# A change to a kernel

A Trainium2 kernel in raw Bass. Each change is traced through the code before it is run; then its result is given, and at the end why.

## The inputs

From the reference program:

~~~python
kernel_name = 'mk_metaformer_d2_conv_nchw128_r2_895375'
~~~

The reference program's inputs, by name, type and shape:

~~~text
x: float32 [8, 64, 112, 112]
L0_conv_wq: float32 [32, 64]
L0_conv_wk: float32 [32, 64]
L0_conv_wv: float32 [32, 64]
L0_conv_wo: float32 [64, 32]
L0_conv_bn_gamma: float32 [64]
L0_conv_bn_beta: float32 [64]
L0_conv_bn_mean: float32 [64]
L0_conv_bn_var: float32 [64]
L0_ffn_router_w: float32 [64, 8]
L0_ffn_router_b: float32 [8]
L0_ffn_expert_w: float32 [8, 64, 64]
L0_ffn_expert_b: float32 [8, 64]
L1_conv_pos: float32 [1, 64, 8, 8]
L1_conv_W_in: float32 [64, 256]
L1_conv_conv_w: float32 [128, 4]
L1_conv_conv_b: float32 [128]
L1_conv_W_xproj: float32 [128, 36]
L1_conv_W_dt: float32 [4, 128]
L1_conv_b_dt: float32 [128]
L1_conv_A_log: float32 [128, 16]
L1_conv_Dp: float32 [128]
L1_conv_W_out: float32 [128, 64]
L1_ffn_gate_w: float32 [32, 64]
L1_ffn_gate_b: float32 [32]
L1_ffn_weight1: float32 [32, 65, 256]
L1_ffn_weight2: float32 [32, 257, 64]
~~~

## The kernel

This version passes the check below. Parts that the changes do not touch are left out, as marked.

~~~python
from contextlib import ExitStack
import concourse.bass as bass
from concourse import mybir
F32 = mybir.dt.float32
BF16 = mybir.dt.bfloat16
U32 = mybir.dt.uint32
ALU = mybir.AluOpType
ACT = mybir.ActivationFunctionType
AX = mybir.AxisListType
P = 128
C = 64
WIN = 7
# ... lines 13 to 15 left out
WS = 8
ST = WS * WS
CONV = 4
NS = 16
RK = 4
DI = 128
EC = 32
HID = 256
TOPK = 8
BANK = 512
# ... lines 26 to 32 left out
RC = 8
# ... lines 34 to 37 left out
def program(nc, x, wq, wk, wv, wo, gamma, beta, mean, var, router_w, router_b, expert_w, expert_b,
            pos, w_in, conv_w, conv_b, w_xproj, w_dt, b_dt, a_log, d_skip, w_out,
            gate_w, gate_b, weight1, weight2, out, x2, x3, logits, tokens):
    B, _, H, W = x.shape
    HW = H * W
    NP = B // 2
    TA = WIN * W
    NWA = W // WIN
    SA = H // WIN
    TB = WS * W
# ... lines 48 to 55 left out
    with ExitStack() as top:
        def sbuf(name, shape, dt=F32, on=top):
            return on.enter_context(nc.sbuf_tensor(name, shape, dt))
        def psum(name, shape, dt=F32, on=top):
            return on.enter_context(nc.psum_tensor(name, shape, dt))
# ... lines 61 to 88 left out
        w_z = sbuf("w_z", [P, 2, DI])
        w_conv = sbuf("w_conv", [P, 2, CONV, DI])
        conv_bias = sbuf("conv_bias", [P, 1])
# ... lines 92 to 94 left out
        w_dt_full = sbuf("w_dt_full", [P, DI])
        dt_bias = sbuf("dt_bias", [P, 1])
        decay = sbuf("decay", [P, 4, 4])
        spread = sbuf("spread", [P, 4, P])
        w_bc = sbuf("w_bc", [P, 4, 2 * NS])
        rows_bc = sbuf("rows_bc", [P, 8, P], BF16)
        fold = sbuf("fold", [P, 32])
        skip = sbuf("skip", [P, P])
# ... lines 103 to 106 left out
        eps_bn = sbuf("eps_bn", [P, 1])
        eps_6 = sbuf("eps_6", [P, 1])
        one_col = sbuf("one_col", [P, 1])
        with ExitStack() as st:
# ... lines 111 to 117 left out
            rest = sbuf("rest", [48, P], on=st)
# ... lines 119 to 253 left out
        def phase_a():
            HALF = SA // SLOTS
            with ExitStack() as st:
                def sb(name, shape, dt=F32):
                    return [sbuf(f"{name}{i}", shape, dt, st) for i in range(SLOTS)]
                xt = sb("a_x", [P, TA])
                sq = sb("a_sq", [P, TA])
# ... lines 261 to 281 left out
                def sems(name, turn=1):
                    return new_sems("a_" + name, SLOTS, turn)
                pads_zero = new_sem("a_pads")
                x_loaded, stored = sems("loaded", 16), sems("stored", 16)
                xc_ready, sq_ready, var_ready, ln_ready, rstd_ready = (sems(n) for n in ("xc", "sq", "var", "ln", "rstd"))
# ... lines 287 to 291 left out
                xc2_ready, sq2_ready, var2_ready, ln2_ready, rstd2_ready, xn_ready = (
# ... lines 293 to 295 left out
                gate_ready, xg_ready, moe_ready = (sems(n, NE) for n in ("gate", "xg", "moe"))
# ... lines 297 to 302 left out
                with nc.Block() as block:
# ... lines 304 to 364 left out
                    def _(dve):
                        v = nc.vector
                        dve.wait_ge(pads_zero, 2 * SLOTS)
                        with dve.Fori(1, NP * HALF + 1) as it:
# ... lines 369 to 406 left out
                            bias = b_router[0:W, :].unsqueeze(1).broadcast_to(shape)
# ... lines 408 to 411 left out
                            def rows(t):
# ... lines 413 to 491 left out
                    def _(pe):
                        mm = nc.tensor.matmul
                        pe.wait_ge(pads_zero, 2 * SLOTS)
                        def strip(dst, weight, src):
                            for a, b in banks(TA):
                                last = mm(dst[:, a:b], weight, src[:, a:b], start=True, stop=True)
                            return last
                        with pe.Fori(1, NP * HALF + 1) as it:
# ... lines 500 to 578 left out
                            for s in range(SLOTS):
                                for n in range(3):
                                    for a, b in banks(TA):
                                        last = mm(pa[s][:, a:b], b_exp3[:, n, :], gt[s][:, a:b], start=False, stop=(n == 2))
                                last.then_inc(acc_ready[s], 1)
# ... lines 584 to 599 stand in the diff
                    c = ahead.index(name)
                elif core == 0 and kind == FIRST:
                    c = len(ahead) + first_turn.index((0, name))
                elif core >= 1 and kind == LAST:
# ... lines 604 to 611 stand in the diff
                def ring(name, n):
                    return [sb(f"{name}{i}", [P, TB]) for i in range(n)]
                def sem(name, turn=1):
                    return new_sem("b_" + name, turn)
                def sems(name, n=2, turn=1):
                    return [sem(f"{name}{i}", turn) for i in range(n)]
                xt = sb("x", [P, TB])
                xr = sb("xr", [P, TB])
                sq = sb("sq", [P, TB])
                xc = sb("xc", [P, TB])
                seq = sb("seq", [P, NWB, CONV - 1 + ST])
                resets = sb("resets", [P, NWB])
                x3s = sb("x3s", [P, TB])
                sq2 = sb("sq2", [P, TB])
                xl = sb("xl", [P, TB])
# ... lines 627 to 634 stand in the diff
                bt = ring("bt", 2)
                ct = ring("ct", 2)
                aa = ring("a", RA)
# ... lines 638 to 650 stand in the diff
                high_ready, mid_ready, parts_ready, skip_ready, yz_ready = (
                    sems(n) for n in ("high", "mid", "parts", "skip", "yz"))
# ... lines 653 to 658 stand in the diff
                def win(t):
                    return t[:, 0:TB].rearrange("p (r w c) -> p r w c", r=WS, c=WS)
                def seqs(t):
                    return t[:, 0:TB].rearrange("p (w r c) -> p r w c", r=WS, c=WS)
# ... lines 663 to 665 left out
                def wait_made(eng, core, name, it, kind):
                    w, c = place(core, name, it, kind)
                    eng.wait_ge(made[w], c + 2)
                    return ww[w]
                def wait_moved(eng, core, name, it, kind):
                    w, c = place(core, name, it, kind)
                    eng.wait_ge(moved[w], c + 2)
                def read(core, name, it, kind):
                    return moved[place(core, name, it, kind)[0]]
                def before(i, it, kind):
                    if i:
                        return 0, it, kind
                    return (-1, it, kind) if kind == FIRST else (1, it - 1, MIDDLE)
# ... lines 679 to 688 left out
                with nc.Block() as block:
                    @block.sync
                    def _(sp):
# ... lines 692 to 716 left out
                        sp.wait_ge(x3_stored, 16 * (N + 1))
                        sp.wait_ge(lg_stored, 16 * (N + 1))
                        sp.wait_ge(tok_stored, 32 * (N + 1))
                    @block.gpsimd
                    def _(pool):
                        def tile(t, i, it, kind):
                            s = UNIT * i + t
                            wait_block(pool, "C", t, i, it, kind)
                            pool.wait_ge(h_ready[s % RA], used(it, s, RA) + 1)
# ... lines 726 to 749 stand in the diff
                        turn(N, LAST)
                    @block.scalar
                    def _(act):
                        a = nc.scalar.activation
                        def move(core, name, it, kind, dst, func=ACT.Copy, rows=P, cols=slice(0, TB), **more):
                            w = wait_made(act, core, name, it, kind)
                            a(dst, w[0:rows, cols], func, **more).then_inc(read(core, name, it, kind), 1)
                        def move_spread(core, b, name, it, kind, i, cur):
                            if cur is not None:
                                s = UNIT * i + 12 + b
                                act.wait_ge(a_ready[s % RA], used(cur, s, RA) + 1)
                            move(core, f"{name}dt{b}", it, kind, dts[b][:])
                            if cur is not None:
                                act.wait_ge(b_ready[s % RB], used(cur, s, RB) + 1)
                            move(core, f"{name}du{b}", it, kind, dus[b][:])
                        def move_block(core, name, m, it, kind, i, cur):
                            if cur is not None:
                                s = UNIT * i + 4 * (m - 2) + 3
                                if name[-2:] in ("nB", "B1", "B2", "B3"):
                                    act.wait_ge(b_ready[s % RB], used(cur, s, RB) + 1)
                                else:
                                    act.wait_ge(hc_ready[s % RC], used(cur, s, RC) + 1)
# ... lines 772 to 812 stand in the diff
                            act.wait_ge(tok_stored, 32 * o)
# ... lines 814 to 822 stand in the diff
                                wait_spread(act, "dt", t, *here)
                                act.wait_ge(h_ready[s % RA], used(it, s, RA))
                                a(aa[s % RA][:], dts[t % 4][:], ACT.Exp,
# ... lines 826 to 878 stand in the diff
                        move_spread(-1, 2, "n", 0, FIRST, 0, None)
                        move_block(-1, "nC", 0, 0, FIRST, 0, None)
                        for i in range(2):
                            core(i, 1, FIRST)
                        with act.Fori(2, N) as it:
                            for i in range(2):
                                core(i, it, MIDDLE)
# ... lines 886 to 892 stand in the diff
                        v = nc.vector
                        def inputs(t, i, it, kind):
                            s = UNIT * i + t
                            wait_spread(dve, "du", t, i, it, kind)
                            wait_block(dve, "B", t, i, it, kind)
                            dve.wait_ge(h_ready[(s - RB) % RA], used(it, s - RB, RA) + 1)
                            v.tensor_tensor(bb[s % RB][:], dus[t % 4][:], bt[t // 4 % 2][:], ALU.mult).then_inc(b_ready[s % RB], 1)
                        def scan(s, it):
                            dve.wait_ge(a_ready[s % RA], used(it, s, RA) + 1)
                            dve.wait_ge(b_ready[s % RB], used(it, s, RB) + 1)
                            dve.wait_ge(hc_ready[(s - RA) % RC], used(it, s - RA, RC) + 1)
                            v.tensor_tensor_scan(hh[s % RA][:], aa[s % RA][:], bb[s % RB][:], 0.0,
                                                 ALU.mult, ALU.add).then_inc(h_ready[s % RA], 1)
                        def norm(core, it, kind, o, seq_free):
                            dve.wait_ge(rstd_ready, o + 1)
                            wait_moved(dve, core, "xc", it, kind)
# ... lines 909 to 939 stand in the diff
                            dve.wait_ge(xr_loaded, 16 * o + 16)
                            v.tensor_tensor(win(x3s), seqs(w), win(xr), ALU.add).then_inc(read(core, "out", it, kind), 1)
                        def final_norm(core, it, kind, o):
                            dve.wait_ge(rstd2_ready, o + 1)
# ... lines 944 to 972 stand in the diff
                            for i in range(2):
                                core(i, it, MIDDLE)
                        for i in range(2):
                            core(i, N, LAST)
# ... lines 977 to 981 left out
                    def _(pe):
                        mm = nc.tensor.matmul
                        def product(core, name, it, kind):
                            w, c = place(core, name, it, kind)
                            pe.wait_ge(moved[w], c + 1)
                            return ww[w]
                        def strip(core, name, it, kind, weight, src, rows=slice(0, P)):
                            w = product(core, name, it, kind)
                            for lo, hi in banks(TB):
                                last = mm(w[rows, lo:hi], weight, src[:, lo:hi], start=True, stop=True)
                            last.then_inc(made[place(core, name, it, kind)[0]], 1)
                        def windows(core, name, it, kind, weights, shifts):
                            w = product(core, name, it, kind)
                            for lo, hi in banks(TB):
                                for n, (weight, shift) in enumerate(zip(weights, shifts)):
                                    last = mm(w[:, lo:hi], weight, seq[:, lo // ST:hi // ST, shift:shift + ST],
                                              start=(n == 0), stop=(n == len(weights) - 1))
                            last.then_inc(made[place(core, name, it, kind)[0]], 1)
                        def norm_start(core, it, kind, o):
                            pe.wait_ge(x_loaded, 16 * o + 16)
                            strip(core, "xc", it, kind, center[:], xt)
# ... lines 1003 to 1030 stand in the diff
                                s = UNIT * i + 4 * row + b
                                pe.wait_ge(hc_ready[s % RC], used(it, s, RC) + 1)
# ... lines 1033 to 1039 stand in the diff
                            for i in range(2):
                                pe.wait_ge(yz_ready[i], o + 1)
                            w = product(core, "out", it, kind)
                            for lo, hi in banks(TB):
                                for i in range(2):
                                    last = mm(w[C * i:C * i + C, lo:hi], w_out_t[:], yz[i][:, lo:hi], start=True, stop=True)
                            last.then_inc(made[place(core, "out", it, kind)[0]], 1)
                        def final_norm_start(core, it, kind, o):
                            wait_moved(pe, core, "out", it, kind)
                            strip(core, "xc2", it, kind, center[:], x3s)
                        def final_norm_end(core, it, kind, o):
                            pe.wait_ge(sq2_ready, o + 1)
                            strip(core, "var2", it, kind, average[:], sq2)
                        def final_products(core, it, kind, o):
                            pe.wait_ge(xl_ready, o + 1)
                            strip(core, "lgp", it, kind, w_gate[:], xl, rows=slice(0, 2 * EC))
                            for name, n0, n1 in (("tok0", 0, 4), ("tok1", 4, NCH)):
                                w = product(core, name, it, kind)
                                for n in range(n0, n1):
# ... lines 1059 to 1123 stand in the diff
                        spread_block(-1, 2, "n", 0, FIRST, 0, None)
                        state_block(-1, "nC", 4, 0, FIRST, 0)
                        for i in range(2):
                            core(i, 1, FIRST)
# ... lines 1128 to 1137 left out
        def phase_c():
            IMG = min(4, B)
            R = IMG * EC
            CK = TB if HW // TB % 2 == 0 else TB // 2
            NK = HW // CK
            with ExitStack() as st:
                def sb(name, shape, dt=F32):
                    return sbuf("c_" + name, shape, dt, st)
                def sem(name, turn=0):
                    return new_sem("c_" + name, turn)
# ... lines 1148 to 1161 left out
                rows = sb("rows", [R, TOPK, C])
# ... lines 1163 to 1183 left out
                for tile in range(B // IMG):
# ... lines 1185 to 1190 left out
                    with nc.Block() as block:
# ... lines 1192 to 1283 left out
                        def _(pe):
                            mm = nc.tensor.matmul
# ... lines 1286 to 1342 left out
~~~

## The check

Each version is built for the chip and then run in the instruction-level simulator with its race detector on. The run must end, and the outputs must be finite and agree with the reference within bounds. A version can fail by a data race, a semaphore race, a deadlock, NaN or inf, wrong values, a read of memory that it has not written, or a refusal by the build. The simulator fills memory that was never written with NaN and refuses most reads of bytes that still belong to an earlier tile.

## Change 1, to the kernel above

~~~diff
--- before.py
+++ after.py
@@ -584,16 +584,19 @@
         def phase_b():
             N = NP * SB
             final = ("out", "xc2", "var2", "lgp", "tok0", "tok1")
-            ahead = ("xc", "var", "z", "conv", "pre", "xp", "ndt0", "ndu0", "ndt1", "ndu1", "nB", "ndt2", "ndu2", "nC")
-            core0 = ("dt3", "du3", "B1", "C1", "z", "conv", "B2", "C2", "out", "pre", "xc2", "var2", "xp", "B3", "C3",
+            ahead = ("xc", "var", "conv0", "conv1", "z0", "z1", "pre0", "pre1", "xp0", "xp1",
+                     "ndt0", "ndu0", "ndt1", "ndu1", "nB", "ndt2", "ndu2", "nC")
+            core0 = ("dt3", "du3", "B1", "C1", "out", "B2", "C2", "xc", "xc2", "var", "var2", "B3", "C3",
                      "lgp", "tok0", "tok1", "ndt0", "ndu0", "ndt1", "ndu1", "nB", "ndt2", "ndu2", "nC")
-            core1 = ("dt3", "du3", "xc", "B1", "C1", "var", "z", "conv", "B2", "C2", "pre", "xp", "B3", "C3",
-                     "ndt0", "ndu0", "ndt1", "ndu1", "nB", "ndt2", "ndu2", "nC")
+            core1 = ("dt3", "du3", "B1", "C1", "conv0", "conv1", "z0", "z1", "B2", "C2", "pre0", "pre1", "B3", "C3",
+                     "xp0", "xp1", "ndt0", "ndu0", "ndt1", "ndu1", "nB", "ndt2", "ndu2", "nC")
             whole = [(0, n) for n in core0] + [(1, n) for n in core1]
             first_turn = [(0, n) for n in core0 if n not in final]
-            last_turn = [(0, n) for n in core0] + [(1, n) for n in core1 if n not in ahead] + [(2, n) for n in final]
+            last_turn = ([(0, n) for n in core0 if n not in ("xc", "var")] +
+                         [(1, n) for n in core1 if n not in ahead] + [(2, n) for n in final])
             TURN = len(whole)
-            assert TURN % 2 == 0 and N >= 3
+            NW = 3
+            assert TURN % NW == 0 and N >= 3
             MIDDLE, FIRST, LAST = "middle", "first", "last"
             def place(core, name, it, kind):
                 if core == -1:
@@ -604,8 +607,8 @@
                     c = len(ahead) - len(final) + TURN * (N - 1) + last_turn.index((core, name))
                 else:
                     c = len(ahead) - len(final) - TURN + whole.index((core, name))
-                    return c % 2, it * (TURN // 2) + c // 2
-                return c % 2, c // 2
+                    return c % NW, it * (TURN // NW) + c // NW
+                return c % NW, c // NW
             with ExitStack() as st:
                 def sb(name, shape, dt=F32):
                     return sbuf("b_" + name, shape, dt, st)
@@ -627,8 +630,12 @@
                 lg = sb("lg", [2 * EC, TB])
                 tok = sb("tok", [P, TB])
                 gate = ring("gate", 2)
+                gate_next = sb("gate_next", [P, TB])
                 yz = ring("yz", 2)
-                u, dt, dtu, t1, t2, rest = (sb(n, [P, TB]) for n in ("u", "dt", "dtu", "t1", "t2", "rest"))
+                u = ring("u", 2)
+                dt = ring("dt", 2)
+                dtu = ring("dtu", 2)
+                rest = sq
                 parts = [sb(f"parts{i}", [P, TB], BF16) for i in range(2)]
                 dts = ring("dts", 4)
                 dus = ring("dus", 4)
@@ -638,13 +645,13 @@
                 bb = ring("b", RB)
                 hh = ring("h", RA)
                 hc = ring("hc", RC)
-                ww = [psum(f"b_w{i}", [P, 2 * BANK], F32, st) for i in range(2)]
-                yy = [psum(f"b_y{i}", [P, 2 * BANK], F32, st) for i in range(2)]
+                ww = [psum(f"b_w{i}", [P, 2 * BANK], F32, st) for i in range(NW)]
+                yy = psum("b_y", [P, 2 * BANK], F32, st)
                 pads_zero = sem("pads", 0)
                 x_loaded, xr_loaded, x3_stored, lg_stored = (sem(n, 16) for n in ("loaded", "xrl", "x3st", "lgst"))
                 tok_stored = sem("tokst", 32)
-                made = sems("made")
-                moved = sems("moved")
+                made = sems("made", NW)
+                moved = sems("moved", NW)
                 sq_ready, rstd_ready, xn_ready, seq_ready = (sem(n) for n in ("sq", "rstd", "xn", "seq"))
                 abs_ready, e_ready, l_ready, dt_ready, dtu_ready, reset_ready = (
                     sems(n) for n in ("abs", "e", "l", "dt", "dtu", "reset"))
@@ -653,6 +660,7 @@
                 a_ready, h_ready = (sems(n, RA, TILES // RA) for n in ("a", "h"))
                 b_ready = sems("b", RB, TILES // RB)
                 hc_ready = sems("hc", RC, TILES // RC)
+                gate1_ready = sem("gate1")
                 folded = sem("fold", 8)
                 sq2_ready, rstd2_ready, xl_ready = (sem(n) for n in ("sq2", "rstd2", "xl"))
                 nc.all_engine_barrier()
@@ -726,24 +734,23 @@
                             if t % 4 == 0:
                                 pool.wait_ge(folded, 8 * it + s // 4 - RC // 4 + 1)
                             nc.gpsimd.tensor_tensor(hc[s % RC][:], hh[s % RA][:], ct[t // 4 % 2][:], ALU.mult).then_inc(hc_ready[s % RC], 1)
-                        def products(i, o, cur):
-                            if cur is not None:
-                                wait_moved(pool, cur[0], "du3", *cur[1:])
+                        def products(i, o):
                             pool.wait_ge(dt_ready[i], o + 1)
-                            nc.gpsimd.tensor_tensor(dtu[:], dt[:], u[:], ALU.mult).then_inc(dtu_ready[i], 1)
+                            nc.gpsimd.tensor_tensor(dtu[i][:], dt[i][:], u[i][:], ALU.mult).then_inc(dtu_ready[i], 1)
                             pool.wait_ge(dtu_ready[i], o + 1)
-                            first = dt[:].rearrange("p (w t) -> p w t", t=ST)[:, :, 0]
+                            first = dt[i][:].rearrange("p (w t) -> p w t", t=ST)[:, :, 0]
                             nc.gpsimd.tensor_tensor(first, first, resets[:], ALU.add).then_inc(reset_ready[i], 1)
                         def turn(it, kind):
                             for i in range(2):
                                 for t in range(UNIT):
                                     tile(t, i, it, kind)
-                                    if t == 9 and not (i and kind == LAST):
-                                        products(1 - i, it + i, (i, it, kind))
+                                    if i and kind != LAST and t in (11, 13):
+                                        products((t - 11) // 2, it + 1)
                         nc.gpsimd.memset(seq[:], 0.0).then_inc(pads_zero, 1)
                         nc.gpsimd.memset(resets[:], RESET).then_inc(pads_zero, 1)
                         pool.wait_ge(pads_zero, 2)
-                        products(0, 1, None)
+                        for i in range(2):
+                            products(i, 1)
                         turn(1, FIRST)
                         with pool.Fori(2, N) as it:
                             turn(it, MIDDLE)
@@ -772,41 +779,46 @@
                             move(core, name, it, kind, (bt if "B" in name else ct)[m % 2][:])
                         def norm_start(core, it, kind, o):
                             act.wait_ge(seq_ready, o)
+                            act.wait_ge(parts_ready[1], o)
                             w = wait_made(act, core, "xc", it, kind)
                             a(sq[:], w[:, 0:TB], ACT.Square).then_inc(sq_ready, 1)
                             a(xc[:], w[:, 0:TB], ACT.Copy).then_inc(read(core, "xc", it, kind), 1)
-                        def norm_end(core, it, kind):
-                            move(core, "var", it, kind, sq[:], ACT.Ln, bias=eps_6[:])
-                            wait_moved(act, core, "var", it, kind)
-                            a(sq[:], sq[:], ACT.Exp, scale=-0.5).then_inc(rstd_ready, 1)
-                        def silus(core, it, kind, i, o):
-                            act.wait_ge(yz_ready[i], o)
-                            move(core, "z", it, kind, gate[i][:], ACT.Silu)
-                            act.wait_ge(skip_ready[1 - i], o + i)
-                            act.wait_ge(dtu_ready[1 - i], o + i)
-                            move(core, "conv", it, kind, u[:], ACT.Silu, bias=conv_bias[:])
-                        def softplus_start(core, it, kind, i, o):
-                            act.wait_ge(dt_ready[1 - i], o + i)
-                            w = wait_made(act, core, "pre", it, kind)
-                            a(t1[:], w[:, 0:TB], ACT.Abs, bias=dt_bias[:]).then_inc(abs_ready[i], 1)
-                            a(t2[:], w[:, 0:TB], ACT.Relu, bias=dt_bias[:]).then_inc(read(core, "pre", it, kind), 1)
-                        def softplus_exp(i, o):
-                            act.wait_ge(abs_ready[i], o + 1)
-                            a(t1[:], t1[:], ACT.Exp, scale=-1.0).then_inc(e_ready[i], 1)
-                        def softplus_ln(i, o):
-                            act.wait_ge(e_ready[i], o + 1)
-                            a(t1[:], t1[:], ACT.Ln, bias=one_col[:]).then_inc(l_ready[i], 1)
-                        def high_part(core, it, kind, i):
-                            w = wait_made(act, core, "xp", it, kind)
-                            a(parts[i][:], w[:, 0:TB], ACT.Copy).then_inc(high_ready[i], 1)
+                        def norm_ends(core, it, kind, names):
+                            steps = {"var": (sq, eps_6, rstd_ready), "var2": (sq2, eps_bn, rstd2_ready)}
+                            for name in names:
+                                move(core, name, it, kind, steps[name][0][:], ACT.Ln, bias=steps[name][1][:])
+                            for name in names:
+                                wait_moved(act, core, name, it, kind)
+                                a(steps[name][0][:], steps[name][0][:], ACT.Exp, scale=-0.5).then_inc(steps[name][2], 1)
+                        def silus(core, it, kind, o):
+                            for i in range(2):
+                                act.wait_ge(skip_ready[i], o)
+                                act.wait_ge(dtu_ready[i], o)
+                                move(core, f"conv{i}", it, kind, u[i][:], ACT.Silu, bias=conv_bias[:])
+                            act.wait_ge(yz_ready[0], o)
+                            move(core, "z0", it, kind, gate[0][:], ACT.Silu)
+                            act.wait_ge(gate1_ready, o)
+                            move(core, "z1", it, kind, gate_next[:], ACT.Silu)
+                        def softplus_start(core, it, kind, o):
+                            for i in range(2):
+                                w = wait_made(act, core, f"pre{i}", it, kind)
+                                a(dtu[i][:], w[:, 0:TB], ACT.Abs, bias=dt_bias[:]).then_inc(abs_ready[i], 1)
+                                a(dt[i][:], w[:, 0:TB], ACT.Relu, bias=dt_bias[:]).then_inc(read(core, f"pre{i}", it, kind), 1)
+                            for i in range(2):
+                                act.wait_ge(abs_ready[i], o + 1)
+                                a(dtu[i][:], dtu[i][:], ACT.Exp, scale=-1.0).then_inc(e_ready[i], 1)
+                        def softplus_end(o):
+                            for i in range(2):
+                                act.wait_ge(e_ready[i], o + 1)
+                                a(dtu[i][:], dtu[i][:], ACT.Ln, bias=one_col[:]).then_inc(l_ready[i], 1)
+                        def high_parts(core, it, kind):
+                            for i in range(2):
+                                w = wait_made(act, core, f"xp{i}", it, kind)
+                                a(parts[i][:], w[:, 0:TB], ACT.Copy).then_inc(high_ready[i], 1)
                         def final_norm_start(core, it, kind):
                             w = wait_made(act, core, "xc2", it, kind)
                             a(sq2[:], w[:, 0:TB], ACT.Square).then_inc(sq2_ready, 1)
                             a(xl[:], w[:, 0:TB], ACT.Copy).then_inc(read(core, "xc2", it, kind), 1)
-                        def final_norm_end(core, it, kind):
-                            move(core, "var2", it, kind, sq2[:], ACT.Ln, bias=eps_bn[:])
-                            wait_moved(act, core, "var2", it, kind)
-                            a(sq2[:], sq2[:], ACT.Exp, scale=-0.5).then_inc(rstd2_ready, 1)
                         def final_moves(core, it, kind, o):
                             act.wait_ge(lg_stored, 16 * o)
                             move(core, "lgp", it, kind, lg[:], ACT.Identity, rows=2 * EC, bias=b_gate[:])
@@ -814,9 +826,9 @@
                             move(core, "tok0", it, kind, tok[:, 0:BANK], cols=slice(0, BANK))
                             move(core, "tok1", it, kind, tok[:, BANK:TB], cols=slice(0, TB - BANK))
                         def core(i, it, kind):
-                            ends = kind == LAST and i == 1
-                            finals = kind != FIRST and i == 0
-                            n, o = 1 - i, it + i
+                            prepares = i == 1 and kind != LAST
+                            norms = i == 0 and kind != LAST
+                            finals = i == 0 and kind != FIRST
                             here = (i, it, kind)
                             for t in range(UNIT):
                                 s = UNIT * i + t
@@ -826,53 +838,49 @@
                                   scale=decay[:, t % 4, t // 4:t // 4 + 1]).then_inc(a_ready[s % RA], 1)
                                 if t == 0:
                                     move_spread(i, 3, "", it, kind, i - 1, it)
-                                    if i and not ends:
-                                        norm_start(i, it, kind, o)
                                 if t == 1:
                                     move_block(i, "B1", 1, it, kind, i, it)
                                 if t == 2:
                                     move_block(i, "C1", 1, it, kind, i, it)
-                                    if i and not ends:
-                                        norm_end(i, it, kind)
-                                if t == 5 and not ends:
-                                    silus(i, it, kind, n, o)
-                                if t == 6:
+                                if t == 7 and prepares:
+                                    silus(*here, it + 1)
+                                if t == 6 + i:
                                     move_block(i, "B2", 2, it, kind, i, it)
                                     move_block(i, "C2", 2, it, kind, i, it)
-                                if t == 8:
-                                    if not ends:
-                                        softplus_start(i, it, kind, n, o)
-                                    if finals:
-                                        final_norm_start(i, it, kind)
-                                    if not ends:
-                                        softplus_exp(n, o)
+                                if t == 7 and norms:
+                                    norm_start(*here, it + 1)
+                                if t == 8 and finals:
+                                    final_norm_start(*here)
+                                if t == 9 and i == 0:
+                                    norm_ends(*here, ["var"] * norms + ["var2"] * finals)
+                                if t == 9 and prepares:
+                                    softplus_start(*here, it + 1)
                                 if t == 9:
-                                    if finals:
-                                        final_norm_end(i, it, kind)
-                                    if not ends:
-                                        softplus_ln(n, o)
-                                        high_part(i, it, kind, n)
                                     move_block(i, "B3", 3, it, kind, i, it)
                                 if t == 10:
                                     move_block(i, "C3", 3, it, kind, i, it)
+                                    if prepares:
+                                        softplus_end(it + 1)
+                                        high_parts(*here)
                                 if t == 12 and finals:
-                                    final_moves(i, it, kind, it - 1)
-                                if t == 13 and not ends:
+                                    final_moves(*here, it - 1)
+                                if kind == LAST and i:
+                                    continue
+                                if t == 13:
                                     move_spread(i, 0, "n", it, kind, i, it)
-                                if t == 14 and not ends:
+                                if t == 14:
                                     move_spread(i, 1, "n", it, kind, i, it)
                                     move_block(i, "nB", 4, it, kind, i, it)
-                                if t == 15 and not ends:
+                                if t == 15:
                                     move_spread(i, 2, "n", it, kind, i, it)
                                     move_block(i, "nC", 4, it, kind, i, it)
                         here = (-1, 0, FIRST)
                         norm_start(*here, 1)
-                        norm_end(*here)
-                        silus(*here, 0, 1)
-                        softplus_start(*here, 0, 1)
-                        softplus_exp(0, 1)
-                        softplus_ln(0, 1)
-                        high_part(*here, 0)
+                        norm_ends(*here, ["var"])
+                        silus(*here, 1)
+                        softplus_start(*here, 1)
+                        softplus_end(1)
+                        high_parts(*here)
                         move_spread(-1, 0, "n", 0, FIRST, 0, None)
                         move_spread(-1, 1, "n", 0, FIRST, 0, None)
                         move_block(-1, "nB", 0, 0, FIRST, 0, None)
@@ -886,7 +894,7 @@
                         for i in range(2):
                             core(i, N, LAST)
                         final_norm_start(2, N, LAST)
-                        final_norm_end(2, N, LAST)
+                        norm_ends(2, N, LAST, ["var2"])
                         final_moves(2, N, LAST, N)
                     @block.vector
                     def _(dve):
@@ -909,31 +917,34 @@
                             v.tensor_tensor(xc[:], xc[:], sq[:], ALU.mult).then_inc(xn_ready, 1)
                             dve.wait_ge(xn_ready, o + 1)
                             if seq_free:
-                                wait_moved(dve, 0, "conv", it, kind)
+                                wait_moved(dve, before(0, it, kind)[0], "z1", *before(0, it, kind)[1:])
                             v.tensor_tensor(seq[:, :, CONV - 1:].rearrange("p w (r c) -> p r w c", c=WS), win(xc),
                                             pos_t[:].rearrange("p (r c) -> p r c", c=WS).unsqueeze(2).broadcast_to([P, WS, NWB, WS]),
                                             ALU.add).then_inc(seq_ready, 1)
                         def steps(i, o, cur):
                             dve.wait_ge(l_ready[i], o + 1)
-                            wait_moved(dve, *cur[0:1], "pre", *cur[1:])
-                            if cur[0] >= 0:
-                                wait_moved(dve, cur[0], "dt3", *cur[1:])
-                                dve.wait_ge(dtu_ready[1 - i], o + i)
-                            v.tensor_tensor(dt[:], t1[:], t2[:], ALU.add).then_inc(dt_ready[i], 1)
+                            wait_moved(dve, cur[0], f"pre{i}", *cur[1:])
+                            v.tensor_tensor(dt[i][:], dt[i][:], dtu[i][:], ALU.add).then_inc(dt_ready[i], 1)
                         def low_parts(i, o, cur):
                             h = slice(C, P)
-                            w = wait_made(dve, cur[0], "xp", *cur[1:])
+                            w = wait_made(dve, cur[0], f"xp{i}", *cur[1:])
                             dve.wait_ge(high_ready[i], o + 1)
                             dve.wait_ge(parts_ready[1 - i], o + i)
-                            v.tensor_tensor(rest[h, :], w[h, 0:TB], parts[i][h, :], ALU.subtract).then_inc(read(cur[0], "xp", *cur[1:]), 1)
-                            wait_moved(dve, cur[0], "xp", *cur[1:])
+                            v.tensor_tensor(rest[h, :], w[h, 0:TB], parts[i][h, :], ALU.subtract).then_inc(read(cur[0], f"xp{i}", *cur[1:]), 1)
+                            wait_moved(dve, cur[0], f"xp{i}", *cur[1:])
                             v.tensor_copy(parts[i][h, :], rest[h, :]).then_inc(mid_ready[i], 1)
                             dve.wait_ge(mid_ready[i], o + 1)
                             q = slice(96, P)
                             v.tensor_tensor(parts[i][q, :], rest[q, :], parts[i][q, :], ALU.subtract).then_inc(parts_ready[i], 1)
-                        def gated(i, it, rows):
+                        def gated(i, o, rows):
                             dve.wait_ge(folded, rows)
-                            v.tensor_tensor(yz[i][:], yy[i][:, 0:TB], gate[i][:], ALU.mult).then_inc(yz_ready[i], 1)
+                            if i:
+                                dve.wait_ge(gate1_ready, o + 1)
+                            v.tensor_tensor(yz[i][:], yy[:, 0:TB], gate[i][:], ALU.mult).then_inc(yz_ready[i], 1)
+                        def gate_over(it, kind):
+                            wait_moved(dve, before(0, it, kind)[0], "z1", *before(0, it, kind)[1:])
+                            dve.wait_ge(yz_ready[1], it)
+                            v.tensor_copy(gate[1][:], gate_next[:]).then_inc(gate1_ready, 1)
                         def residual(core, it, kind, o):
                             w = wait_made(dve, core, "out", it, kind)
                             dve.wait_ge(x3_stored, 16 * o)
@@ -944,29 +955,31 @@
                             wait_moved(dve, core, "xc2", it, kind)
                             v.tensor_tensor(xl[:], xl[:], sq2[:], ALU.mult).then_inc(xl_ready, 1)
                         def core(i, it, kind):
-                            ends = kind == LAST and i == 1
                             finals = kind != FIRST and i == 0
-                            n, o, here = 1 - i, it + i, (i, it, kind)
+                            here = (i, it, kind)
                             for t in range(UNIT):
                                 s = UNIT * i + t
                                 inputs(t, *here)
                                 if not (kind == FIRST and s == 0):
                                     scan(s - 1, it)
-                                if t == 4 and i and not ends:
-                                    norm(*here, o, True)
-                                if t == 5 and not (kind == FIRST and i == 0):
-                                    gated(1 - i, it, 8 * it + 4 * i + 8 - 8)
-                                if t == 7 and finals:
+                                if t == 4 and not (kind == FIRST and i == 0):
+                                    gated(1 - i, it - 1 + i, 8 * it + 4 * i)
+                                if t == 5 and i == 0:
+                                    gate_over(it, kind)
+                                if t == 6 and finals:
                                     residual(*here, it - 1)
-                                if t == 10 and not ends:
-                                    low_parts(n, o, here)
-                                    steps(n, o, here)
+                                if t == 10 and i == 0 and kind != LAST:
+                                    norm(*here, it + 1, True)
                                 if t == 11 and finals:
                                     final_norm(*here, it - 1)
+                                if t in (11, 12) and i and kind != LAST:
+                                    steps(t - 11, it + 1, here)
+                                    low_parts(t - 11, it + 1, here)
                         dve.wait_ge(pads_zero, 2)
                         norm(-1, 0, FIRST, 1, False)
-                        low_parts(0, 1, (-1, 0, FIRST))
-                        steps(0, 1, (-1, 0, FIRST))
+                        for i in range(2):
+                            steps(i, 1, (-1, 0, FIRST))
+                            low_parts(i, 1, (-1, 0, FIRST))
                         for i in range(2):
                             core(i, 1, FIRST)
                         with dve.Fori(2, N) as it:
@@ -1003,28 +1016,32 @@
                         def norm_end(core, it, kind, o):
                             pe.wait_ge(sq_ready, o + 1)
                             strip(core, "var", it, kind, average[:], sq)
-                        def project(core, it, kind, i, o):
+                        def conv(core, it, kind, i, o):
                             pe.wait_ge(seq_ready, o + 1)
-                            windows(core, "z", it, kind, [w_z[:, i, :]], [CONV - 1])
-                            windows(core, "conv", it, kind, [w_conv[:, i, k, :] for k in range(CONV)], range(CONV))
-                        def pre(core, it, kind):
-                            wait_moved(pe, core, "conv", it, kind)
-                            strip(core, "pre", it, kind, w_dt_full[:], u)
-                        def xp(core, it, kind):
-                            strip(core, "xp", it, kind, w_bc[:].rearrange("p a n -> p (a n)"), u)
+                            windows(core, f"conv{i}", it, kind, [w_conv[:, i, k, :] for k in range(CONV)], range(CONV))
+                        def gates(core, it, kind):
+                            for i in range(2):
+                                windows(core, f"z{i}", it, kind, [w_z[:, i, :]], [CONV - 1])
+                        def pres(core, it, kind):
+                            for i in range(2):
+                                wait_moved(pe, core, f"conv{i}", it, kind)
+                                strip(core, f"pre{i}", it, kind, w_dt_full[:], u[i])
+                        def xps(core, it, kind):
+                            for i in range(2):
+                                strip(core, f"xp{i}", it, kind, w_bc[:].rearrange("p a n -> p (a n)"), u[i])
                         def spread_block(core, b, name, it, kind, i, o):
                             if o is not None:
                                 pe.wait_ge(reset_ready[i], o + 1)
-                            strip(core, f"{name}dt{b}", it, kind, spread[:, b, :], dt)
-                            strip(core, f"{name}du{b}", it, kind, spread[:, b, :], dtu)
+                            strip(core, f"{name}dt{b}", it, kind, spread[:, b, :], dt[i])
+                            strip(core, f"{name}du{b}", it, kind, spread[:, b, :], dtu[i])
                         def state_block(core, name, m, it, kind, i, o=None):
                             if o is not None:
                                 pe.wait_ge(parts_ready[i], o + 1)
                             strip(core, name, it, kind, rows_bc[:, m, :], parts[i])
                         def skip_start(i, it):
-                            pe.wait_ge(yz_ready[i], it)
+                            pe.wait_ge(yz_ready[1 - i], it + i)
                             for lo, hi in banks(TB):
-                                last = mm(yy[i][:, lo:hi], skip[:], u[:, lo:hi], start=True, stop=False)
+                                last = mm(yy[:, lo:hi], skip[:], u[i][:, lo:hi], start=True, stop=False)
                             last.then_inc(skip_ready[i], 1)
                         def fold_row(i, it, row):
                             for b in range(4):
@@ -1033,7 +1050,7 @@
                             for lo, hi in banks(TB):
                                 for b in range(4):
                                     s = UNIT * i + 4 * row + b
-                                    last = mm(yy[i][32 * b:32 * b + 32, lo:hi], fold[:], hc[s % RC][:, lo:hi],
+                                    last = mm(yy[32 * b:32 * b + 32, lo:hi], fold[:], hc[s % RC][:, lo:hi],
                                               start=False, stop=(row == 3))
                             last.then_inc(folded, 1)
                         def out(core, it, kind, o):
@@ -1059,65 +1076,72 @@
                                     last = nc.tensor.transpose(w[:, (n - n0) * P:(n - n0 + 1) * P], xl[:, n * P:(n + 1) * P], ident[:])
                                 last.then_inc(made[place(core, name, it, kind)[0]], 1)
                         def core(i, it, kind):
-                            ends = kind == LAST and i == 1
-                            finals = kind != FIRST and i == 0
+                            prepares = i == 1 and kind != LAST
+                            norms = i == 0 and kind != LAST
+                            finals = i == 0 and kind != FIRST
                             n, o, here = 1 - i, it + i, (i, it, kind)
                             for t in range(UNIT):
                                 if t == 0:
-                                    skip_start(i, it)
                                     spread_block(i, 3, "", it, kind, i, None)
-                                    if i and not ends:
-                                        norm_start(*here, o)
                                 if t == 1:
                                     state_block(i, "B1", 1, it, kind, i)
                                 if t == 2:
                                     state_block(i, "C1", 5, it, kind, i)
-                                    if i and not ends:
-                                        norm_end(*here, o)
-                                if t == 3 and not (kind == FIRST and i == 0):
-                                    fold_row(1 - i, it - (1 - i), 3)
-                                if t == 5 and not ends:
-                                    project(*here, n, o)
+                                    if prepares:
+                                        conv(*here, 0, o)
+                                if t == 3:
+                                    if not (kind == FIRST and i == 0):
+                                        fold_row(1 - i, it - (1 - i), 3)
+                                    if prepares:
+                                        conv(*here, 1, o)
+                                        gates(*here)
+                                if t == 5 and finals:
+                                    out(*here, it - 1)
                                 if t == 6:
+                                    skip_start(i, it)
                                     state_block(i, "B2", 2, it, kind, i)
                                     state_block(i, "C2", 6, it, kind, i)
-                                if t == 6 and finals:
-                                    out(*here, it - 1)
+                                    if norms:
+                                        norm_start(*here, it + 1)
                                 if t == 7:
                                     fold_row(i, it, 0)
-                                if t == 8:
-                                    if not ends:
-                                        pre(*here)
                                     if finals:
                                         final_norm_start(*here, it - 1)
-                                if t == 9:
+                                if t == 8:
+                                    if norms:
+                                        norm_end(*here, it + 1)
                                     if finals:
                                         final_norm_end(*here, it - 1)
-                                    if not ends:
-                                        xp(*here)
+                                    if prepares:
+                                        pres(*here)
+                                if t == 9:
                                     state_block(i, "B3", 3, it, kind, i)
                                 if t == 10:
                                     state_block(i, "C3", 7, it, kind, i)
+                                    if prepares:
+                                        xps(*here)
                                 if t == 11:
                                     fold_row(i, it, 1)
-                                if t == 12 and finals:
-                                    final_products(*here, it - 1)
-                                if t == 13 and not ends:
+                                    if finals:
+                                        final_products(*here, it - 1)
+                                if t == 13 and not (kind == LAST and i):
                                     spread_block(i, 0, "n", it, kind, n, o)
-                                if t == 14 and not ends:
+                                if t == 14 and not (kind == LAST and i):
                                     spread_block(i, 1, "n", it, kind, n, None)
                                     state_block(i, "nB", 0, it, kind, n, o)
-                                if t == 15 and not ends:
-                                    spread_block(i, 2, "n", it, kind, n, None)
-                                    state_block(i, "nC", 4, it, kind, n)
                                 if t == 15:
+                                    if not (kind == LAST and i):
+                                        spread_block(i, 2, "n", it, kind, n, None)
+                                        state_block(i, "nC", 4, it, kind, n)
                                     fold_row(i, it, 2)
                         here = (-1, 0, FIRST)
                         norm_start(*here, 1)
                         norm_end(*here, 1)
-                        project(*here, 0, 1)
-                        pre(*here)
-                        xp(*here)
+                        conv(*here, 0, 1)
+                        conv(*here, 1, 1)
+                        gates(*here)
+                        pres(*here)
+                        xps(*here)
                         spread_block(-1, 0, "n", 0, FIRST, 0, 1)
                         spread_block(-1, 1, "n", 0, FIRST, 0, None)
                         state_block(-1, "nB", 0, 0, FIRST, 0, 1)
~~~

### Trace

1. Hunks in order.
 - Name lists: `z`, `conv`, `pre`, `xp` become pairs in `ahead` and `core1`; `xc`, `var` move to `core0`. `last_turn` drops core 0's `xc`, `var`; `NW = 3`.
 - `place`: the return lines use `NW`.
 - Buffers: `gate_next` is added; `u`, `dt`, `dtu` become rings of 2; `t1`, `t2` go; `rest = sq`.
 - PSUM: `ww` has three pairs of banks and `yy` one. `made`, `moved` have three semaphores, and `gate1_ready` is new.
 - Pool: both `products` run at t = 11, 13 of core 1.
 - ACT: norms move to core 0; silus, softplus and high parts of both halves move to core 1.
 - DVE: `norm`, `steps`, `low_parts`, `gated` move, and `gate_over` is new.
 - PE: the strips are reordered to match.

2. PSUM space. `ww` takes 3 × 2 banks and `yy` 2 banks: 8 of 8, at 2 KiB each. That fits, if nothing else in phase B holds PSUM.

3. List lengths. `core0` is 13 names through `C3`, then 11: 24. `core1` is 14 through `C3`, then 10: 24. `TURN = 48`, and 48 % 3 = 0, so the assert holds. `ahead` has 10 + 8 = 18 names and `first_turn` 24 − 6 = 18. Core 1 of the first turn gets 18 − 6 − 48 + 24 + 48 = 36, which is 18 + 18. The first turn is contiguous, and a middle turn advances 16 uses per pair.

4. `rest = sq`. Could the DVE write `rest` while `sq` is still in use? DVE writes it at core 1, t = 11 and 12, after its own `norm` of core 0, t = 10, which waited `rstd_ready` and followed `xn_ready`. The PE read for `var` ended before ACT moved that product. In the other direction, `act.wait_ge(parts_ready[1], o)` holds the next Square; for it = 1, o = 2 is the value after the preparation's `low_parts(1)`. `low_parts(1)` itself waits `parts_ready[0]`. Closed.

5. `dt[i]`, `dtu[i]` overwritten by Abs and Relu at core 1, t = 9. The last readers are the `dt3`, `du3` strips of each core; ACT has moved these at t = 0 after waiting `made`, so PE finished them. Pool's read-modify-write preceded them through `reset_ready`. `steps` adds in place after `l_ready` and the `pre{i}` move. Closed.

6. `u[i]`. `silus` waits `skip_ready[i]` and `dtu_ready[i]` at o = it + 1. `skip_start(1, it)` is at PE t = 6, before the ACT use at t = 7. The earlier `xp` reads precede the `conv` products on PE, whose matmuls complete in program order, as the Trainium skill says on TensorE. Closed.

7. Gate and `yy`. `gate_over` at turn it waits `yz_ready[1]` ≥ it; with a start of 1, the wait is met at it = 1, and at it = 2 by the `gated(1, 1)` of t = 4 just before. `gated(1, 1)` waits `gate1_ready` ≥ 2, met by turn 1's copy. `z1` waits `gate1_ready` ≥ it + 1. `skip_start(0, it)` waits `yz_ready[1]` ≥ it, and `skip_start(1, it)` waits `yz_ready[0]` ≥ it + 1, so the single `yy` is read before it is restarted. Closed.

8. `place` in the last turn. Which branch does core 0 take? The unchanged line is `elif core >= 1 and kind == LAST:`. Core 0 with LAST therefore falls to the `else`, which uses `whole.index`. `whole` still counts `xc` at index 7 and `var` at 9. The PE makes those only under `norms = i == 0 and kind != LAST`, and ACT moves them under the same condition. Core 0 of turn N thus skips two positions that its own numbering reserves. Earlier, core 0's LAST names were the full list, so the branch was consistent.

9. The numbers for core 0, it = N. The base is 18 − 6 − 48 = −36, and pair = index % 3.
 - `out`: index 4, pair 1, use 16N + (−32 // 3) = 16N − 11.
 - `xc`: index 7, pair 1, use 16N − 10, never made.
 - `xc2`: index 8, pair 2, use 16N − 10; its predecessor is `B2`, index 5, which is moved.
 - `var2`: index 10, pair 1, use 16N − 9.
 `wait_moved` needs c + 2 after move c, so after `out` `moved[1]` stands at 16N − 9. `final_norm_end` calls `strip(..., "var2", ...)`, and `product` does `pe.wait_ge(moved[w], c + 1)`, here ≥ 16N − 8. One increment is missing: that of `xc`.

10. Can anything else raise `moved[1]`? Each pair-1 increment comes from a move of a product that PE makes. The next pair-1 names of the last turn follow `var2` on PE's in-order stream, which stands at the wait. The `moved` increments are attached to ACT and DVE moves that first wait `made`; ACT reaches `norm_ends(..., ["var2"])` at t = 9 and waits `made[1]` ≥ 16N − 7, which PE cannot supply. So PE waits on `moved[1]` and ACT on `made[1]`. DVE and Pool then starve at the next B, C and spread tiles, and SP at the stores. The second skip (`var`, pair 0) would stop `C3`, index 12, likewise.

11. The numbering of cores 1 and 2 is inconsistent too: `last_turn` gives core 1's `dt3` position 22 of the turn, where core 0's `whole` numbering already puts `ndu2`. This comes after the stop. The turns before the last run, since their numbering is contiguous (step 3).

12. Weighing. Every new buffer reuse examined is closed by a wait, and the first and middle turns number consistently. The last turn's core 0 asks for a move of `xc` that no instruction performs; this depends on no schedule and is met on every run at t = 8 of turn N. The forecast is a hang, with PE at the `var2` wait, before any wrong value could be compared.

Verdict before the run: it deadlocks (chance of passing: 3 in 100).

### Result

The version deadlocked.

~~~text
DeadlockException: Deadlock detected!
simulate(): machine quiescent with 26 timeline(s) still parked — deadlock:
  core 0 I-1400: parked on SemWait { wait: SyncWait { sync_type: semaphore, id: 110, ant_name: Some("b_moved1"), wait_mode: sem_ge_imm, wait_value: Some(890), wait_reg: None }, receive_overhead_ns: 0 }
  core 0 I-1684: parked on SemWait { wait: SyncWait { sync_type: semaphore, id: 144, ant_name: Some("b_h2"), wait_mode: sem_ge_imm, wait_value: Some(451), wait_reg: None }, receive_overhead_ns: 35 }
  core 0 I-2374: parked on SemWait { wait: SyncWait { sync_type: semaphore, id: 107, ant_name: Some("b_made1"), wait_mode: sem_ge_imm, wait_value: Some(889), wait_reg: None }, receive_overhead_ns: 8 }
  core 0 I-3208: parked on SemWait { wait: SyncWait { sync_type: semaphore, id: 140, ant_name: Some("b_a2"), wait_mode: sem_ge_imm, wait_value: Some(451), wait_reg: None }, receive_overhead_ns: 11 }
  core 0 I-4071: parked on SemWait { wait: SyncWait { sync_type: semaphore, id: 110, ant_name: Some("b_moved1"), wait_mode: sem_ge_imm, wait_value: Some(888), wait_reg: None }, receive_overhead_ns: 29 }
[cut]
~~~

## Trying a fix

Steps 8 to 10 found it: with N = 56, `b_moved1` ≥ 888 (I-4071) is PE's wait for `var2`, and `b_made1` ≥ 889 (I-2374) is ACT's. Core 0 of the last turn needs `last_turn` numbering too, which also mends `C3` and step 11.

~~~diff
--- before.py
+++ after.py
@@ -604,5 +604,5 @@
                 elif core == 0 and kind == FIRST:
                     c = len(ahead) + first_turn.index((0, name))
-                elif core >= 1 and kind == LAST:
+                elif kind == LAST:
                     c = len(ahead) - len(final) + TURN * (N - 1) + last_turn.index((core, name))
                 else:
~~~

Both branches start the turn at the same base, so without `xc` and `var` core 0 runs through 22 contiguous positions and core 1 starts at 22. PE and ACT follow that order, and each product waits only for the one three before. The pairs rotate differently in the last turn, with no new buffer. The main risk is the left-out tails of DVE and PE, whose `gated` argument now feeds a wait, or a race that the hang hid. Chance of passing: 84 in 100.

The patched version passed the check.

The run confirms the numbering cure and that no race or later deadlock was hidden behind the hang; the patched version was not run on a chip. The patch cures the fault, adds no wait and gives up no part of the change. No other place needs mending. That a left-out tail calls `gated` was a guess. "each product waits only for the one three before" is false: `out` also waits for both `yz_ready`.

## Why change 1 failed

The rule comes from the code: every use that `place` numbers ahead of another use of the same pair must be both made and moved, because `product` waits for the move of the pair's previous use. Before the change core 0 made and moved all its names in the last turn too, so `whole` and `last_turn` gave it the same numbers, and that protected the old branch. The semaphore waits cannot be met, so a chip would hang too (not run).

The trace in hindsight. The verdict of a deadlock was right. Steps 8 to 10 decided it: the branch, the missing `xc` increment and the two waits that follow from it.

One statement in step 10 is false: "DVE and Pool then starve at the next B, C and spread tiles". The message shows `b_a2` 451 and `b_h2` 451, likely DVE in `scan` for the missing `aa` tile and Pool waiting for `h_ready`.

Step 11's second fault recounts true: core 1's `dt3` takes position 22, `ndu2`'s place under `whole`. The patched version lacks it, since core 0 then ends at 21. Step 7's starting value of 1 rests on the left-out `new_sem`; the run of the patched version supports it.

To carry over. When a change drops names from one turn's numbering list, check for each core and kind of turn which list `place` really uses, and that every numbered use with a later use of its pair behind it is both made and moved.
